# Reordering the per-slot schedule of the ScalarE, VectorE and TensorE streams in a four-layer cross-attention kernel

A Trainium2 kernel in raw Bass, reviewed for correctness before it was run.

## The reference

~~~python
import numpy as np
import jax
import jax.numpy as jnp
def _softmax(x, axis=-1):
    return jax.nn.softmax(x, axis=axis)
def _gelu(x):
    return jax.nn.gelu(x, approximate=True)
def _silu(x):
    return jax.nn.silu(x)
def _sigmoid(x):
    return jax.nn.sigmoid(x)
def _layernorm(x, axis=-1, eps=1e-05):
    m = jnp.mean(x, axis=axis, keepdims=True)
    v = jnp.var(x, axis=axis, keepdims=True)
    return (x - m) / jnp.sqrt(v + eps)
def _scatter_add(tgt, idx, src, axis=0):
    return tgt.at[idx].add(src)
def _segment_sum(src, seg, n):
    return jax.ops.segment_sum(src, seg, n)
kernel_name = 'mk_xattn_seq_d4_seqx_r8_1eadba'
def setup_inputs(seed: int=0):
    np.random.seed(seed)
    _w = jnp.asarray
    def _rec_inputs():
        import jax
        import jax.numpy as jnp
        _rk = jax.random.key(seed)
        x = 7.22e-05 + 1 * jax.random.normal(jax.random.fold_in(_rk, 1), (64, 128, 128), jnp.float32)
        _lenS = 128 - jax.random.randint(jax.random.fold_in(_rk, 7), (64,), 0, max(1, 128 // 4) + 1, jnp.int32)
        _lenS2 = 77 - jax.random.randint(jax.random.fold_in(_rk, 8), (64,), 0, max(1, 77 // 4) + 1, jnp.int32)
        _ctx_2048P = jax.random.normal(jax.random.fold_in(_rk, 11), (64, 16, 256), jnp.float32)
        _ctx_2048c = jax.random.dirichlet(jax.random.fold_in(_rk, 511), 0.3 * jnp.ones((16,), jnp.float32), (64, 77))
        _ctx_2048t = jnp.einsum('bsk,bkd->bsd', _ctx_2048c, _ctx_2048P)
        _ctx_2048t = _ctx_2048t * jax.lax.rsqrt(jnp.mean(jnp.square(_ctx_2048t)) + 1e-12) * 0.953939
        ctx_2048 = -1.39393e-06 + 0.999914 * (_ctx_2048t + 0.3 * jax.random.normal(jax.random.fold_in(_rk, 611), (64, 77, 256), jnp.float32))
        _validS = jnp.arange(128)[None, :] < _lenS[:, None]
        _validS2 = jnp.arange(77)[None, :] < _lenS2[:, None]
        _causal = jnp.tril(jnp.ones((128, 128), dtype=bool))
        mask_S_fk1 = jnp.where(_validS[0], 1.0, 0.0).astype(jnp.float32)
        mask_S_fk0 = jnp.where(_validS[0], 0.0, 1.0).astype(jnp.float32)
        return (x, ctx_2048, mask_S_fk1, mask_S_fk0)
    x, ctx_2048, mask_S_fk1, mask_S_fk0 = _rec_inputs()
    def _L0_xattn_setup():
        import jax, jax.numpy as jnp
        import numpy as np
        D_MODEL = 128
        N_HEADS = 16
        N_KV_HEADS = 4
        HEAD_DIM = D_MODEL // N_HEADS
        SPEAKER_DIM = 256
        EPS = 1e-05
        def rmsnorm(x, w, eps=EPS):
            xf = x.astype(jnp.float32)
            inv = jax.lax.rsqrt(jnp.mean(xf * xf, axis=-1, keepdims=True) + eps)
            return (xf * inv).astype(x.dtype) * w
        key = jax.random.key(seed)
        ks = jax.random.split(key, 7)
        B, T, S = (4, 256, 64)
        x = jax.random.normal(ks[0], (B, T, D_MODEL), dtype=jnp.float32)
        cond = jax.random.normal(ks[1], (B, S, SPEAKER_DIM), dtype=jnp.float32)
        sq = 0.02
        wq = jax.random.normal(ks[2], (D_MODEL, N_HEADS * HEAD_DIM), dtype=jnp.float32) * sq
        wk = jax.random.normal(ks[3], (SPEAKER_DIM, N_KV_HEADS * HEAD_DIM), dtype=jnp.float32) * sq
        wv = jax.random.normal(ks[4], (SPEAKER_DIM, N_KV_HEADS * HEAD_DIM), dtype=jnp.float32) * sq
        wo = jax.random.normal(ks[5], (N_HEADS * HEAD_DIM, D_MODEL), dtype=jnp.float32) * sq
        norm_w = jnp.ones((D_MODEL,), dtype=jnp.float32)
        return {'x': x, 'cond': cond, 'wq': wq, 'wk': wk, 'wv': wv, 'wo': wo, 'norm_w': norm_w}
    _L0_xattn_all = _L0_xattn_setup()
    _L0_xattn_in = {k: v for k, v in _L0_xattn_all.items() if k in ('wq', 'wk', 'wv', 'wo', 'norm_w')}
    del _L0_xattn_all
    def _L1_xattn_setup():
        import jax, jax.numpy as jnp
        import numpy as np
        HEADS = 16
        HEAD_DIM = 64
        SUPPRESS = 20.0
        key = jax.random.key(seed)
        ks = jax.random.split(key, 8)
        B, HW, C, T, CT = (8, 512, 128, 77, 256)
        inner = HEADS * HEAD_DIM
        scale = 0.02
        return {'hidden_states': jax.random.normal(ks[0], (B, HW, C), jnp.float32), 'encoder_hidden_states': jax.random.normal(ks[1], (B, T, CT), jnp.float32), 'mask_A': (jax.random.uniform(ks[2], (HW,)) > 0.5).astype(jnp.float32), 'mask_B': (jax.random.uniform(ks[3], (HW,)) > 0.5).astype(jnp.float32), 'Wq': jax.random.normal(ks[4], (C, inner), jnp.float32) * scale, 'Wk': jax.random.normal(ks[5], (CT, inner), jnp.float32) * scale, 'Wv': jax.random.normal(ks[6], (CT, inner), jnp.float32) * scale, 'Wo': jax.random.normal(ks[7], (inner, C), jnp.float32) * scale, 'bo': jnp.zeros((C,), jnp.float32), 'token_indices_A': jnp.array([2, 3], dtype=jnp.int64), 'token_indices_B': jnp.array([5, 6], dtype=jnp.int64)}
    _L1_xattn_all = _L1_xattn_setup()
    _L1_xattn_in = {k: v for k, v in _L1_xattn_all.items() if k in ('Wq', 'Wk', 'Wv', 'Wo', 'bo', 'token_indices_A', 'token_indices_B')}
    del _L1_xattn_all
    def _L2_xattn_setup():
        import jax, jax.numpy as jnp
        import numpy as np
        D_MODEL = 128
        N_HEADS = 16
        N_KV_HEADS = 4
        HEAD_DIM = D_MODEL // N_HEADS
        SPEAKER_DIM = 256
        EPS = 1e-05
        def rmsnorm(x, w, eps=EPS):
            xf = x.astype(jnp.float32)
            inv = jax.lax.rsqrt(jnp.mean(xf * xf, axis=-1, keepdims=True) + eps)
            return (xf * inv).astype(x.dtype) * w
        key = jax.random.key(seed)
        ks = jax.random.split(key, 7)
        B, T, S = (4, 256, 64)
        x = jax.random.normal(ks[0], (B, T, D_MODEL), dtype=jnp.float32)
        cond = jax.random.normal(ks[1], (B, S, SPEAKER_DIM), dtype=jnp.float32)
        sq = 0.02
        wq = jax.random.normal(ks[2], (D_MODEL, N_HEADS * HEAD_DIM), dtype=jnp.float32) * sq
        wk = jax.random.normal(ks[3], (SPEAKER_DIM, N_KV_HEADS * HEAD_DIM), dtype=jnp.float32) * sq
        wv = jax.random.normal(ks[4], (SPEAKER_DIM, N_KV_HEADS * HEAD_DIM), dtype=jnp.float32) * sq
        wo = jax.random.normal(ks[5], (N_HEADS * HEAD_DIM, D_MODEL), dtype=jnp.float32) * sq
        norm_w = jnp.ones((D_MODEL,), dtype=jnp.float32)
        return {'x': x, 'cond': cond, 'wq': wq, 'wk': wk, 'wv': wv, 'wo': wo, 'norm_w': norm_w}
    _L2_xattn_all = _L2_xattn_setup()
    _L2_xattn_in = {k: v for k, v in _L2_xattn_all.items() if k in ('wq', 'wk', 'wv', 'wo', 'norm_w')}
    del _L2_xattn_all
    def _L3_xattn_setup():
        import jax, jax.numpy as jnp
        import numpy as np
        HEADS = 16
        HEAD_DIM = 64
        SUPPRESS = 20.0
        key = jax.random.key(seed)
        ks = jax.random.split(key, 8)
        B, HW, C, T, CT = (8, 512, 128, 77, 256)
        inner = HEADS * HEAD_DIM
        scale = 0.02
        return {'hidden_states': jax.random.normal(ks[0], (B, HW, C), jnp.float32), 'encoder_hidden_states': jax.random.normal(ks[1], (B, T, CT), jnp.float32), 'mask_A': (jax.random.uniform(ks[2], (HW,)) > 0.5).astype(jnp.float32), 'mask_B': (jax.random.uniform(ks[3], (HW,)) > 0.5).astype(jnp.float32), 'Wq': jax.random.normal(ks[4], (C, inner), jnp.float32) * scale, 'Wk': jax.random.normal(ks[5], (CT, inner), jnp.float32) * scale, 'Wv': jax.random.normal(ks[6], (CT, inner), jnp.float32) * scale, 'Wo': jax.random.normal(ks[7], (inner, C), jnp.float32) * scale, 'bo': jnp.zeros((C,), jnp.float32), 'token_indices_A': jnp.array([2, 3], dtype=jnp.int64), 'token_indices_B': jnp.array([5, 6], dtype=jnp.int64)}
    _L3_xattn_all = _L3_xattn_setup()
    _L3_xattn_in = {k: v for k, v in _L3_xattn_all.items() if k in ('Wq', 'Wk', 'Wv', 'Wo', 'bo', 'token_indices_A', 'token_indices_B')}
    del _L3_xattn_all
    return {'x': x, 'ctx_2048': ctx_2048, 'mask_S_fk1': mask_S_fk1, 'mask_S_fk0': mask_S_fk0, 'L0_xattn_wq': _L0_xattn_in['wq'], 'L0_xattn_wk': _L0_xattn_in['wk'], 'L0_xattn_wv': _L0_xattn_in['wv'], 'L0_xattn_wo': _L0_xattn_in['wo'], 'L0_xattn_norm_w': _L0_xattn_in['norm_w'], 'L1_xattn_Wq': _L1_xattn_in['Wq'], 'L1_xattn_Wk': _L1_xattn_in['Wk'], 'L1_xattn_Wv': _L1_xattn_in['Wv'], 'L1_xattn_Wo': _L1_xattn_in['Wo'], 'L1_xattn_bo': _L1_xattn_in['bo'], 'L1_xattn_token_indices_A': _L1_xattn_in['token_indices_A'], 'L1_xattn_token_indices_B': _L1_xattn_in['token_indices_B'], 'L2_xattn_wq': _L2_xattn_in['wq'], 'L2_xattn_wk': _L2_xattn_in['wk'], 'L2_xattn_wv': _L2_xattn_in['wv'], 'L2_xattn_wo': _L2_xattn_in['wo'], 'L2_xattn_norm_w': _L2_xattn_in['norm_w'], 'L3_xattn_Wq': _L3_xattn_in['Wq'], 'L3_xattn_Wk': _L3_xattn_in['Wk'], 'L3_xattn_Wv': _L3_xattn_in['Wv'], 'L3_xattn_Wo': _L3_xattn_in['Wo'], 'L3_xattn_bo': _L3_xattn_in['bo'], 'L3_xattn_token_indices_A': _L3_xattn_in['token_indices_A'], 'L3_xattn_token_indices_B': _L3_xattn_in['token_indices_B']}
def reference(x, ctx_2048, mask_S_fk1, mask_S_fk0, L0_xattn_wq, L0_xattn_wk, L0_xattn_wv, L0_xattn_wo, L0_xattn_norm_w, L1_xattn_Wq, L1_xattn_Wk, L1_xattn_Wv, L1_xattn_Wo, L1_xattn_bo, L1_xattn_token_indices_A, L1_xattn_token_indices_B, L2_xattn_wq, L2_xattn_wk, L2_xattn_wv, L2_xattn_wo, L2_xattn_norm_w, L3_xattn_Wq, L3_xattn_Wk, L3_xattn_Wv, L3_xattn_Wo, L3_xattn_bo, L3_xattn_token_indices_A, L3_xattn_token_indices_B):
    import jax
    import jax.numpy as jnp
    def _L0_xattn_ref(x, cond, wq, wk, wv, wo, norm_w):
        import jax, jax.numpy as jnp
        import numpy as np
        D_MODEL = 128
        N_HEADS = 16
        N_KV_HEADS = 4
        HEAD_DIM = D_MODEL // N_HEADS
        SPEAKER_DIM = 256
        EPS = 1e-05
        def rmsnorm(x, w, eps=EPS):
            xf = x.astype(jnp.float32)
            inv = jax.lax.rsqrt(jnp.mean(xf * xf, axis=-1, keepdims=True) + eps)
            return (xf * inv).astype(x.dtype) * w
        B, T, _ = x.shape
        S = cond.shape[1]
        n_rep = N_HEADS // N_KV_HEADS
        residual = x
        xn = rmsnorm(x, norm_w)
        q = (xn @ wq).reshape(B, T, N_HEADS, HEAD_DIM)
        k = (cond @ wk).reshape(B, S, N_KV_HEADS, HEAD_DIM)
        v = (cond @ wv).reshape(B, S, N_KV_HEADS, HEAD_DIM)
        qg = q.reshape(B, T, N_KV_HEADS, n_rep, HEAD_DIM)
        scale = 1.0 / np.sqrt(HEAD_DIM).astype(np.float32)
        scores = jnp.einsum('btgrd,bsgd->bgrts', qg, k) * scale
        attn = jax.nn.softmax(scores.astype(jnp.float32), axis=-1).astype(q.dtype)
        out = jnp.einsum('bgrts,bsgd->btgrd', attn, v).reshape(B, T, N_HEADS * HEAD_DIM)
        return residual + out @ wo
    def _L1_xattn_ref(hidden_states, encoder_hidden_states, mask_A, mask_B, Wq, Wk, Wv, Wo, bo, token_indices_A, token_indices_B):
        import jax, jax.numpy as jnp
        import numpy as np
        HEADS = 16
        HEAD_DIM = 64
        SUPPRESS = 20.0
        B, HW, C = hidden_states.shape
        T = encoder_hidden_states.shape[1]
        residual = hidden_states
        q = hidden_states @ Wq
        k = encoder_hidden_states @ Wk
        v = encoder_hidden_states @ Wv
        q = q.reshape(B, HW, HEADS, HEAD_DIM).transpose(0, 2, 1, 3)
        k = k.reshape(B, T, HEADS, HEAD_DIM).transpose(0, 2, 1, 3)
        v = v.reshape(B, T, HEADS, HEAD_DIM).transpose(0, 2, 1, 3)
        scale = HEAD_DIM ** (-0.5)
        logits = jnp.einsum('bhqd,bhkd->bhqk', q, k) * scale
        suppress_A_in = 1.0 - mask_A
        suppress_B_in = 1.0 - mask_B
        col_bias = jnp.zeros((HW, T), logits.dtype)
        col_bias = col_bias.at[:, token_indices_A].set((-SUPPRESS * suppress_A_in)[:, None])
        col_bias = col_bias.at[:, token_indices_B].set((-SUPPRESS * suppress_B_in)[:, None])
        logits = logits + col_bias[None, None, :, :]
        probs = jax.nn.softmax(logits, axis=-1)
        out = jnp.einsum('bhqk,bhkd->bhqd', probs, v)
        out = out.transpose(0, 2, 1, 3).reshape(B, HW, HEADS * HEAD_DIM)
        out = out @ Wo + bo
        out = out + residual
        return out
    def _L2_xattn_ref(x, cond, wq, wk, wv, wo, norm_w):
        import jax, jax.numpy as jnp
        import numpy as np
        D_MODEL = 128
        N_HEADS = 16
        N_KV_HEADS = 4
        HEAD_DIM = D_MODEL // N_HEADS
        SPEAKER_DIM = 256
        EPS = 1e-05
        def rmsnorm(x, w, eps=EPS):
            xf = x.astype(jnp.float32)
            inv = jax.lax.rsqrt(jnp.mean(xf * xf, axis=-1, keepdims=True) + eps)
            return (xf * inv).astype(x.dtype) * w
        B, T, _ = x.shape
        S = cond.shape[1]
        n_rep = N_HEADS // N_KV_HEADS
        residual = x
        xn = rmsnorm(x, norm_w)
        q = (xn @ wq).reshape(B, T, N_HEADS, HEAD_DIM)
        k = (cond @ wk).reshape(B, S, N_KV_HEADS, HEAD_DIM)
        v = (cond @ wv).reshape(B, S, N_KV_HEADS, HEAD_DIM)
        qg = q.reshape(B, T, N_KV_HEADS, n_rep, HEAD_DIM)
        scale = 1.0 / np.sqrt(HEAD_DIM).astype(np.float32)
        scores = jnp.einsum('btgrd,bsgd->bgrts', qg, k) * scale
        attn = jax.nn.softmax(scores.astype(jnp.float32), axis=-1).astype(q.dtype)
        out = jnp.einsum('bgrts,bsgd->btgrd', attn, v).reshape(B, T, N_HEADS * HEAD_DIM)
        return residual + out @ wo
    def _L3_xattn_ref(hidden_states, encoder_hidden_states, mask_A, mask_B, Wq, Wk, Wv, Wo, bo, token_indices_A, token_indices_B):
        import jax, jax.numpy as jnp
        import numpy as np
        HEADS = 16
        HEAD_DIM = 64
        SUPPRESS = 20.0
        B, HW, C = hidden_states.shape
        T = encoder_hidden_states.shape[1]
        residual = hidden_states
        q = hidden_states @ Wq
        k = encoder_hidden_states @ Wk
        v = encoder_hidden_states @ Wv
        q = q.reshape(B, HW, HEADS, HEAD_DIM).transpose(0, 2, 1, 3)
        k = k.reshape(B, T, HEADS, HEAD_DIM).transpose(0, 2, 1, 3)
        v = v.reshape(B, T, HEADS, HEAD_DIM).transpose(0, 2, 1, 3)
        scale = HEAD_DIM ** (-0.5)
        logits = jnp.einsum('bhqd,bhkd->bhqk', q, k) * scale
        suppress_A_in = 1.0 - mask_A
        suppress_B_in = 1.0 - mask_B
        col_bias = jnp.zeros((HW, T), logits.dtype)
        col_bias = col_bias.at[:, token_indices_A].set((-SUPPRESS * suppress_A_in)[:, None])
        col_bias = col_bias.at[:, token_indices_B].set((-SUPPRESS * suppress_B_in)[:, None])
        logits = logits + col_bias[None, None, :, :]
        probs = jax.nn.softmax(logits, axis=-1)
        out = jnp.einsum('bhqk,bhkd->bhqd', probs, v)
        out = out.transpose(0, 2, 1, 3).reshape(B, HW, HEADS * HEAD_DIM)
        out = out @ Wo + bo
        out = out + residual
        return out
    x = _L0_xattn_ref(x, ctx_2048, L0_xattn_wq, L0_xattn_wk, L0_xattn_wv, L0_xattn_wo, L0_xattn_norm_w)
    x = _L1_xattn_ref(x, ctx_2048, mask_S_fk1, mask_S_fk0, L1_xattn_Wq, L1_xattn_Wk, L1_xattn_Wv, L1_xattn_Wo, L1_xattn_bo, L1_xattn_token_indices_A, L1_xattn_token_indices_B)
    x = _L2_xattn_ref(x, ctx_2048, L2_xattn_wq, L2_xattn_wk, L2_xattn_wv, L2_xattn_wo, L2_xattn_norm_w)
    x = _L3_xattn_ref(x, ctx_2048, mask_S_fk1, mask_S_fk0, L3_xattn_Wq, L3_xattn_Wk, L3_xattn_Wv, L3_xattn_Wo, L3_xattn_bo, L3_xattn_token_indices_A, L3_xattn_token_indices_B)
    return x
_drawn_inputs = setup_inputs
def setup_inputs(seed=0):
    import zlib
    import numpy as np
    out = dict(_drawn_inputs(seed))
    spreads = {'L0_xattn_norm_w': (1.0, 0.6),
     'L1_xattn_bo': (0.0, 0.1),
     'L2_xattn_norm_w': (1.0, 0.6),
     'L3_xattn_bo': (0.0, 0.1)}
    factors = {'mask_S_fk1': 8.0,
     'mask_S_fk0': 8.0,
     'L0_xattn_wq': 8.0,
     'L0_xattn_wk': 8.0,
     'L1_xattn_Wq': 8.0,
     'L1_xattn_Wk': 8.0,
     'L2_xattn_wq': 8.0,
     'L2_xattn_wk': 8.0,
     'L3_xattn_Wq': 8.0,
     'L3_xattn_Wk': 8.0}
    for name, (base, spread) in spreads.items():
        noise = np.random.default_rng([zlib.crc32(name.encode()), seed]).standard_normal(out[name].shape)
        drawn = base * np.exp(spread * noise) if base else spread * noise
        out[name] = jnp.asarray(drawn.astype(out[name].dtype))
    for name, factor in factors.items():
        out[name] = (out[name] * factor).astype(out[name].dtype)
    return out
~~~

## The kernel before

This version passed the check below.

Parts that the change does not touch are left out, as marked.

~~~python
from contextlib import ExitStack
import numpy as np
import concourse.bass as bass
from concourse import mybir
ALU = mybir.AluOpType
ACT = mybir.ActivationFunctionType
AX_X = mybir.AxisListType.X
F32 = mybir.dt.float32
F16 = mybir.dt.float16
BF16 = mybir.dt.bfloat16
I32 = mybir.dt.int32
P = 128
H = 16
EPS = 1e-5
SUPPRESS = 20.0
STREAMS = 4
LAYERS = 4
SLOTS = STREAMS * LAYERS
PLACES = [0, 3, 8, 11]
ITEMS = [next((st, la, int(2 * st + PLACES[la] >= SLOTS)) for st in range(STREAMS) for la in range(LAYERS)
              if (2 * st + PLACES[la]) % SLOTS == j) for j in range(SLOTS)]
HI, LO = 0, 1
def build(nc, x_d, ctx_d, mask_a_d, mask_b_d, gqa_w, mha_w, out_d):
    B, T, D = x_d.shape
    S, C = ctx_d.shape[1:]
    KC = C // P
    GD = D // H
    KVG = gqa_w[0]["wk"].shape[1] // GD
    R = H // KVG
    INNER = mha_w[0]["Wq"].shape[1]
    MD = INNER // H
    NOC = INNER // P
    HPC = P // MD
    HS = H * S
    BANK = 512
    NIT = B // STREAMS
    TAIL = max(j for j in range(SLOTS) if ITEMS[j][2]) + 4
    assert T == P and D == P and GD * R * 4 == P and HS <= 3 * BANK
    W_GQA = 16.0
    W_M = 16.0
    W_V = 64.0
    W_P = 4096.0
    MHA_SCALE = float(MD) ** -0.5 / W_M
    Y_SCALE = 1.0 / (W_V * W_V)
    SS_MUL = GD * W_GQA ** 4 / D
    SS_ADD = GD * W_GQA ** 4 * EPS
# ... lines 47 to 60 left out
    HEADS_G = BANK // S
    G_CHUNKS = [(h, min(H, h + HEADS_G)) for h in range(0, H, HEADS_G)]
    V_CHUNKS = [(n, n + BANK) for n in range(0, INNER, BANK)]
    HEADS_O = 6
    HALF = H // 2
# ... lines 66 to 68 left out
    NG = len(G_CHUNKS)
# ... lines 70 to 73 left out
    PER_ITEM = {
# ... lines 75 to 116 left out
    with ExitStack() as ctx:
        def sb(name, shape, dt):
            return ctx.enter_context(nc.sbuf_tensor(name, shape, dt))
        def ps(name, shape):
            return ctx.enter_context(nc.psum_tensor(name, shape, F32))
        def sem(name):
            return ctx.enter_context(nc.semaphore(name))
# ... lines 124 to 206 left out
        V_COL = KVG * S
        X_IN, Y_GQA = slice(0, T), slice(P, 2 * P)
        X_RES = slice(2 * P, 2 * P + D)
        SS_COL = HS + 64
# ... lines 211 to 229 left out
        NB = len(prep_banks)
        NTQ = NOC // 4
        NTK = NOC * KC // 4
        NMM = H * KC // 4
        PREP = NTQ + NTK + NMM
        block = ctx.enter_context(nc.Block())
        @block.sync
        def _(sp):
# ... lines 238 to 270 left out
            def turn(it, j, part, half):
# ... lines 272 to 278 left out
                if exists(it, j - 1):
                    sp.wait_ge(sems[name], at(name, it, j - 1, 16))
                    sp.nop(nofuse=True)
                hs = slice(half * HALF, (half + 1) * HALF)
                sp.dma_start(p_t[j % 2][:, x, hs, :], p_s[j % 2][:, x, hs, :].rearrange("p h s -> p (h s)"), transpose=True).then_inc(sems[name], 16)
            def turn_out(it, j):
                for x, part in ((HI, "hi"), (LO, "lo")):
# ... lines 286 to 323 left out
        def _(pool):
# ... lines 325 to 360 left out
            def slot(it, j):
# ... lines 362 to 368 left out
                if exists(it, j):
                    for k in range(2):
                        hs = slice(k * HALF, (k + 1) * HALF)
                        pool.wait_ge(sems["p_hi"], at("p_hi", it, j, k + 1))
                        pool.tensor_tensor(p_s[par][:, LO, hs, 0:S], probs[:, hs, :], p_s[par][:, HI, hs, 0:S], ALU.subtract).then_inc(sems["p_lo"], 1)
                if is_gqa(j):
                    if exists(it, e) and (layer(e) == 0 or exists(it, u)):
                        x_parts(it, e)
                    if exists(it, p):
                        pool.wait_ge(sems["o_hi"], at("o_hi", it, p, 1))
                        pool.tensor_tensor(o_s[:, LO, :], o_n, o_s[:, HI, :], ALU.subtract).then_inc(sems["o_lo"], 1)
            for j in range(-2, SLOTS):
                slot(0, j)
            with pool.Fori(1, NIT - 1) as it:
                for j in range(SLOTS):
                    slot(it, j)
            for j in range(SLOTS):
                slot(NIT - 1, j)
            for j in range(TAIL):
                slot(NIT, j)
        @block.scalar
        def _(act):
            def high(out, in_, scale):
                return act.activation(out, in_, ACT.Copy, scale=scale)
            def split_out(n):
                act.wait_ge(load_vo, 32 * (n + 1))
                high(wv_m[n][:, HI], st_wv, W_V).then_inc(split_vo, 1)
                high(wo_m[n][:, HI], st_wo, W_V).then_inc(split_vo, 1)
            def fold_high(n):
                for c in range(NMM):
                    k = n * PREP + NTQ + NTK + c
                    act.wait_ge(prep_raw, k + 1)
                    high(m_w[n][:, HI].rearrange("p h k c -> p (h k c)")[:, c * BANK:(c + 1) * BANK], prep_banks[k % NB], W_M).then_inc(prep_hi, 1)
            split_out(0)
            fold_high(0)
            act.wait_ge(load_small, 16 * SMALL_LOADS)
            act.wait_ge(dve_ready, 1)
            for n in range(2):
                high(wq_r[n][:, HI], st_gq[:, n, :].rearrange("p (g a e) -> p g a e", g=KVG, a=1).to_broadcast([P, KVG, 4, R * GD]), W_GQA).then_inc(split_gqa, 1)
                for kc in range(KC):
                    high(wk_r[n][:, HI, kc], st_gk[:, n, kc, :].rearrange("p (g a e) -> p g a e", g=KVG, a=1).to_broadcast([P, KVG, 4 * R, GD]), W_GQA).then_inc(split_gqa, 1)
                high(wv_g[n][:, HI], st_gv[:, n, :, :], W_V).then_inc(split_gqa, 1)
                high(wo_g[n][:, HI], st_go[:, n, :], W_V).then_inc(split_gqa, 1)
            split_out(1)
            fold_high(1)
            def turn_context(it, j):
                act.wait_ge(sems["ct_raw"], at("ct_raw", it, j, 1))
                high(ctx_t[stream(j)][:, HI], ring_t[:, 1, 0:KC * S].rearrange("p (k s) -> p k s", s=S), 1.0).then_inc(sems["ct_hi"], 1)
            def context_chunk(it, j, fam, k):
                b = bank_of(j, fam, k)
                act.wait_ge(sems[fam + "_raw"], at(fam + "_raw", it, j, k + 1))
                if is_gqa(j):
                    if not (isinstance(it, int) and at("kb", it, j, 0) == 0):
                        act.wait_ge(sems["kb"], at("kb", it, j, 0))
                    high(k_rep[:, :, :], ring_c[:, b, 0:KVG * S].rearrange("p (g s) -> p g s", s=S), 1.0)
                    ins = high(v_gqa[j // 2 % 2][0:S, :, HI, 0:GD], ring_c[0:S, b, V_COL:V_COL + KVG * GD].rearrange("p (g d) -> p g d", d=GD), 1.0)
                elif fam == "ctx":
                    h0, h1 = G_CHUNKS[k]
                    ins = high(g_s[:, HI, h0 * S:h1 * S], ring_c[:, b, 0:(h1 - h0) * S], 1.0)
                else:
                    n0, n1 = V_CHUNKS[k]
                    ins = high(v_mha[j // 2 % 2][0:S, HI, n0 // MD:n1 // MD, 0:MD], ring_c[0:S, b, :].rearrange("p (h d) -> p h d", d=MD), 1.0)
                ins.then_inc(sems[fam + "_hi"], 1)
            def exponentials(it, j):
                r = j // 2 % 2
                if is_gqa(j):
                    act.wait_ge(sems["rstd"], at("rstd", it, j, 1))
                if not (isinstance(it, int) and at("p_lo", it, j, 0) == 0):
                    act.wait_ge(sems["p_lo"], at("p_lo", it, j, 0))
                for k in range(2):
                    hs = slice(k * HALF, (k + 1) * HALF)
                    act.wait_ge(sems["s_sub"], at("s_sub", it, j, k + 1))
                    act.activation(probs[:, hs, :], shifted[:, hs, :], ACT.Exp, bias=log_w[:, :],
                                   scale=rstd[:, r:r + 1] if is_gqa(j) else MHA_SCALE).then_inc(sems["p_exp"], 1)
                for k in range(2):
                    hs = slice(k * HALF, (k + 1) * HALF)
                    act.wait_ge(sems["p_exp"], at("p_exp", it, j, k + 1))
                    if k == 0 and exists(it, j - 2):
                        for name in ("hi0", "hi1", "lo0", "lo1"):
                            act.wait_ge(sems["turned_" + name], at("turned_" + name, it, j - 2, 16))
                    high(p_s[j % 2][:, HI, hs, 0:S], probs[:, hs, :], 1.0).then_inc(sems["p_hi"], 1)
            def slot(it, j):
                c, p, e, u = j + 1, j - 1, j + 2, j - 3
                mine = [a for a in chunks(j) if exists(it, a[0])]
                if is_gqa(j):
                    if exists(it, u) and layer(u) == LAYERS - 1:
                        act.wait_ge(sems["xr_raw"], at("xr_raw", it, u, 1))
                        if layer(e) == 0 and exists(it, e):
                            act.wait_ge(sems["ct_raw"], at("ct_raw", it, e, 1))
                        high(x_res[:, :], ring_t[:, 1, X_RES], 1.0).then_inc(sems["xr"], 1)
                    if layer(e) == 0 and exists(it, e):
                        turn_context(it, e)
                    for a in mine[:1]:
                        context_chunk(it, *a)
                    if exists(it, j):
                        exponentials(it, j)
                    for a in mine[1:]:
                        context_chunk(it, *a)
                    if exists(it, p):
                        act.wait_ge(sems["o_norm"], at("o_norm", it, p, 2))
                        if exists(it, p - 2):
                            for part in ("hi", "lo"):
                                act.wait_ge(sems["turned_o_" + part], at("turned_o_" + part, it, p - 2, 16))
                        high(o_s[:, HI, :], o_n, 1.0).then_inc(sems["o_hi"], 1)
                    return
                if exists(it, c):
                    context_chunk(it, c, "ctx", 0)
                if exists(it, j):
                    exponentials(it, j)
                if exists(it, c):
                    act.wait_ge(sems["q_raw"], at("q_raw", it, c, 1))
                    high(q_rep[:, :, :], ring_t[:, 1, :].rearrange("p (g t) -> p g t", t=T), 1.0).then_inc(sems["q_hi"], 1)
                if exists(it, j):
                    context_chunk(it, j, "cv", 0)
                if exists(it, p):
                    act.wait_ge(sems["ot_raw"], at("ot_raw", it, p, 1))
                    high(o_tg[:, HI, :], ring_t[:, 0, 0:T], 1.0).then_inc(sems["ot_hi"], 1)
                if exists(it, j):
                    context_chunk(it, j, "cv", 1)
            for j in range(-2, SLOTS):
                slot(0, j)
            with act.Fori(1, NIT - 1) as it:
                for j in range(SLOTS):
                    slot(it, j)
            for j in range(SLOTS):
                slot(NIT - 1, j)
            for j in range(TAIL):
                slot(NIT, j)
        @block.vector
        def _(dve):
            def low(out, in_, scale, hi):
                return dve.scalar_tensor_tensor(out=out, in0=in_, scalar=scale, in1=hi, op0=ALU.mult, op1=ALU.subtract)
            steps = [0]
            def step(ins):
                steps[0] += 1
                ins.then_inc(dve_step, 1)
                dve.wait_ge(dve_step, steps[0])
            def turned_weights(n):
                for c in range(NTQ + NTK):
                    k = n * PREP + c
                    dve.wait_ge(prep_raw, k + 1)
                    dst = (wq_t if c < NTQ else wk_t).rearrange("p a b -> p (a b)")
                    o = (c if c < NTQ else c - NTQ) * BANK
                    dve.tensor_copy(dst[:, o:o + BANK], prep_banks[k % NB]).then_inc(prep_free, 1)
            def fold_low(n):
                for c in range(NMM):
                    k = n * PREP + NTQ + NTK + c
                    dve.wait_ge(prep_hi, n * NMM + c + 1)
                    part = slice(c * BANK, (c + 1) * BANK)
                    low(m_w[n][:, LO].rearrange("p h k c -> p (h k c)")[:, part], prep_banks[k % NB], W_M,
                        m_w[n][:, HI].rearrange("p h k c -> p (h k c)")[:, part]).then_inc(prep_free, 1)
            def split_out(n):
                dve.wait_ge(split_vo, 2 * (n + 1))
                low(wv_m[n][:, LO], st_wv, W_V, wv_m[n][:, HI]).then_inc(vo_free, 1)
                low(wo_m[n][:, LO], st_wo, W_V, wo_m[n][:, HI]).then_inc(vo_free, 1)
            def selectors():
                step(dve.tensor_copy(part_f[:, 0:1], part_i[:, :]))
                step(dve.tensor_scalar(head_i[:, :], part_i[:, :], int(np.log2(GD)), R - 1, ALU.logical_shift_right, ALU.bitwise_and))
                step(dve.tensor_copy(part_f[:, 1:2], head_i[:, :]))
                for r in range(R):
                    step(dve.tensor_scalar(head_mask[:, r:r + 1], part_f[:, 1:2], float(r), None, ALU.is_equal))
                for k in range(3):
                    step(dve.tensor_scalar(row_sel[:, k:k + 1], part_f[0:6, 0:1], float(k), None, ALU.is_equal))
                    step(dve.tensor_scalar(row_sel[:, 4:5], part_f[0:6, 0:1], float(k + 3), None, ALU.is_equal))
                    step(dve.tensor_tensor(row_sel[:, k:k + 1], row_sel[:, k:k + 1], row_sel[:, 4:5], ALU.add))
                step(dve.tensor_scalar(row_sel[:, 3:4], part_f[0:6, 0:1], 3.0, None, ALU.is_lt))
                tok_flat = tok_f[:, :, :].rearrange("p a b -> p (a b)")
                wrap_flat = tok_w[:, :, :].rearrange("p a b -> p (a b)")
# ... lines 537 to 561 left out
            def split_gqa_weights():
                NSPLIT = 3 + KC
# ... lines 564 to 587 left out
            def turn_context(it, j):
                st = stream(j)
                dve.wait_ge(sems["ct_hi"], at("ct_hi", it, j, 1))
                low(ctx_t[st][:, LO], ring_t[:, 1, 0:KC * S].rearrange("p (k s) -> p k s", s=S), 1.0, ctx_t[st][:, HI]).then_inc(sems["ct_lo"], 1)
            def context_chunk(it, j, fam, k):
                b = bank_of(j, fam, k)
                dve.wait_ge(sems[fam + "_hi"], at(fam + "_hi", it, j, k + 1))
# ... lines 595 to 603 left out
                else:
                    n0, n1 = V_CHUNKS[k]
                    v, hs = v_mha[j // 2 % 2], slice(n0 // MD, n1 // MD)
                    ins = low(v[0:S, LO, hs, 0:MD], ring_c[0:S, b, :].rearrange("p (h d) -> p h d", d=MD), 1.0, v[0:S, HI, hs, 0:MD])
                ins.then_inc(sems[fam + "_lo"], 1)
            def spread_keys(it, j):
                dve.wait_ge(sems["ctx_lo"], at("ctx_lo", it, j, 1))
                for r in range(R):
                    ins = dve.tensor_scalar(k_bd[:, :, r, :], k_rep[:, :, :], head_mask[:, r:r + 1], None, ALU.mult)
                ins.then_inc(sems["kb"], 1)
            def normalise(it, j, k):
                dve.wait_ge(sems["o_raw"], at("o_raw", it, j, k + 1))
                if is_gqa(j):
                    o = so_flat[:, 0:H * 2 * (GD + 1)].rearrange("p (h a d) -> p h a d", a=2, d=GD + 1)
                    r = den_r[:, 0:H].unsqueeze(2)
                    dst, width = o_ng[:, :].rearrange("p (h d) -> p h d", d=GD), [P, H, GD]
                    den = o[:, :, HI, GD:GD + 1]
                    dve.reciprocal(r, den)
                    dve.tensor_copy(dst, o[:, :, LO, 0:GD]).then_inc(sems["o_rcp"], 1)
                    dve.wait_ge(sems["o_rcp"], at("o_rcp", it, j, 1))
                    dve.tensor_tensor(dst, dst, o[:, :, HI, 0:GD], ALU.add).then_inc(sems["o_rcp"], 1)
                    dve.wait_ge(sems["o_rcp"], at("o_rcp", it, j, 2))
                    dve.tensor_tensor(dst, dst, r.to_broadcast(width), ALU.mult).then_inc(sems["o_norm"], 1)
                    return
                else:
                    b0, nb, nh = ((0, 2, HEADS_O), (2, 1, H - 2 * HEADS_O))[k]
                    o = so[:, b0:b0 + nb, 0:nh * (MD + 1)].rearrange("p b (h d) -> p b h d", d=MD + 1)
                    h0 = b0 * HEADS_O
                    r = den_r[:, h0:h0 + nb * nh].rearrange("p (b h a) -> p b h a", h=nh, a=1)
                    dst = o_n[:, h0 * MD:(h0 + nb * nh) * MD].rearrange("p (b h d) -> p b h d", h=nh, d=MD)
                    num, den, width = o[:, :, :, 0:MD], o[:, :, :, MD:MD + 1], [P, nb, nh, MD]
                    if k == 0 and exists(it, j - 2):
                        dve.wait_ge(sems["o_lo"], at("o_lo", it, j - 2, 1))
                dve.reciprocal(r, den).then_inc(sems["o_rcp"], 1)
                dve.wait_ge(sems["o_rcp"], at("o_rcp", it, j, k + 1))
                dve.tensor_tensor(dst, num, r.to_broadcast(width), ALU.mult).then_inc(sems["o_norm"], 1)
            def first_x(it, j):
                dve.wait_ge(sems["x_in"], at("x_in", it, j, 1))
                dve.tensor_copy(x_f[stream(j)][:, :], ring_t[:, 0, X_IN]).then_inc(sems["xg_f32"], 1)
            def finish(it, p):
                st = stream(p)
                if is_gqa(p):
                    dve.wait_ge(sems["yg_raw"], at("yg_raw", it, p, 1))
                else:
                    dve.wait_ge(sems["ym_raw"], at("ym_raw", it, p, 1))
                if layer(p) == LAYERS - 1:
                    dve.wait_ge(sems["xr"], at("xr", it, p, 1))
                    dve.wait_ge(stored[st], 16 * (round_of(it, p) + 1))
                    dve.scalar_tensor_tensor(out=y_out[st][:, :], in0=misc[:, 0:D], scalar=Y_SCALE, in1=x_res[:, :],
                                             op0=ALU.mult, op1=ALU.add).then_inc(sems["out"], 1)
                    return
                y, base = ring_t[:, 0, Y_GQA], x_f[st]
                if not is_gqa(p):
                    dve.wait_ge(sems["xb"], at("xb", it, p, 1))
                    y, base = misc[:, 0:T], x_b[st]
                dve.scalar_tensor_tensor(out=x_f[st][:, :], in0=y, scalar=Y_SCALE, in1=base[:, :],
                                         op0=ALU.mult, op1=ALU.add).then_inc(sems[x_sem(following(p), "f32")], 1)
            def softmax_shift(it, j):
                r = j // 2 % 2
                halves = [slice(k * HALF, (k + 1) * HALF) for k in range(2)]
                for k, hs in enumerate(halves):
                    dve.wait_ge(sems["s_raw"], at("s_raw", it, j, k + 1))
                    if is_gqa(j) and k == 0:
                        dve.tensor_scalar(ms[:, r:r + 1], so_flat[:, SS_COL:SS_COL + 1], SS_MUL, SS_ADD, ALU.mult, ALU.add).then_inc(sems["ms"], 1)
                    dve.tensor_reduce(row_max[:, hs], s_view[:, hs, :], AX_X, ALU.max).then_inc(sems["s_max"], 1)
                for k, hs in enumerate(halves):
                    dve.wait_ge(sems["s_max"], at("s_max", it, j, k + 1))
                    if k == 0 and not (isinstance(it, int) and at("p_exp", it, j, 0) == 0):
                        dve.wait_ge(sems["p_exp"], at("p_exp", it, j, 0))
                    dve.tensor_tensor(shifted[:, hs, :], s_view[:, hs, :], row_max[:, hs].unsqueeze(2).to_broadcast([P, HALF, S]),
                                      ALU.subtract).then_inc(sems["s_sub"], 1)
            def slot(it, j):
                c, p, o, e, u = j + 1, j - 1, j - 2, j + 2, j - 3
                mine = [a for a in chunks(j) if exists(it, a[0])]
                if exists(it, j):
                    softmax_shift(it, j)
                if is_gqa(j):
                    if exists(it, o):
                        finish(it, o)
                    if layer(e) == 0 and exists(it, e):
                        first_x(it, e)
                        turn_context(it, e)
                    for a in mine[:1]:
                        context_chunk(it, *a)
                    if exists(it, u):
                        finish(it, u)
                    if exists(it, p):
                        normalise(it, p, 0)
                        normalise(it, p, 1)
                    for a in mine[1:]:
                        context_chunk(it, *a)
                    return
                if exists(it, c):
                    context_chunk(it, c, "ctx", 0)
                if exists(it, p):
                    normalise(it, p, 0)
                if exists(it, c):
                    spread_keys(it, c)
                    dve.wait_ge(sems["q_hi"], at("q_hi", it, c, 1))
                    low(q_rep[64:128], ring_t[64:128, 1, :].rearrange("p (g t) -> p g t", t=T), 1.0, q_rep[64:128]).then_inc(sems["q_lo"], 1)
                if exists(it, j):
                    context_chunk(it, j, "cv", 0)
                if exists(it, p):
                    dve.wait_ge(sems["ot_hi"], at("ot_hi", it, p, 1))
                    low(o_tg[:, LO, :], ring_t[:, 0, 0:T], 1.0, o_tg[:, HI, :]).then_inc(sems["ot_lo"], 1)
                if exists(it, j):
                    context_chunk(it, j, "cv", 1)
            for j in range(-2, SLOTS):
                slot(0, j)
            with dve.Fori(1, NIT - 1) as it:
                for j in range(SLOTS):
                    slot(it, j)
            for j in range(SLOTS):
                slot(NIT - 1, j)
            for j in range(TAIL):
                slot(NIT, j)
        @block.tensor
        def _(pe):
            def split_product(out, terms):
                passes = [(a[x], b[y]) for a, b in terms for x, y in ((HI, HI), (HI, LO), (LO, HI))]
                for n, (a, b) in enumerate(passes):
                    ins = pe.matmul(out, a, b, start=(n == 0), stop=(n == len(passes) - 1))
                return ins
            def hl(f):
                return f(HI), f(LO)
            pe.wait_ge(ident_ready, 1)
            for n in range(2):
                pe.wait_ge(load_qk, 32 * (n + 1))
                k = n * PREP
                blocks = [(st_wq[:, c * P:(c + 1) * P]) for c in range(NOC)]
                blocks += [(st_wk[:, kc, c * P:(c + 1) * P]) for c in range(NOC) for kc in range(KC)]
                for q in range(0, len(blocks), 4):
                    if k >= NB:
                        pe.wait_ge(prep_free, k - NB + 1)
                    for m in range(4):
                        ins = pe.transpose(prep_banks[k % NB][:, m * P:(m + 1) * P], blocks[q + m], ident[:, :])
                    ins.then_inc(prep_raw, 1)
                    k += 1
                pe.wait_ge(prep_free, n * PREP + NTQ + NTK)
                for q in range(0, H * KC, 4):
                    if k >= NB:
                        pe.wait_ge(prep_free, k - NB + 1)
                    for m in range(4):
                        place, kc = divmod(q + m, KC)
                        r, pair = place // NOC * MD, place % NOC
                        ins = pe.matmul(prep_banks[k % NB][:, m * P:(m + 1) * P], wk_t[r:r + MD, pair, kc * P:(kc + 1) * P],
                                        wq_t[r:r + MD, pair, :], start=True, stop=True)
                    ins.then_inc(prep_raw, 1)
                    k += 1
            pe.wait_ge(prep_free, 2 * PREP)
            pe.wait_ge(vo_free, 4)
            pe.wait_ge(consts_pool, CONSTS)
            pe.wait_ge(dve_ready, 1 + 2 * (KVG + KC * KVG + 2))
            pe.wait_ge(dve_step, DVE_STEPS)
            def turn_context(it, j):
                st = stream(j)
                pe.wait_ge(load_c[st], 16 * (round_of(it, j) + 1))
                for kc in range(KC):
                    ins = pe.transpose(ring_t[:, 1, kc * S:(kc + 1) * S], ctx_nat[st][:, kc * P:(kc + 1) * P], ident[0:S, 0:S])
                ins.then_inc(sems["ct_raw"], 1)
            def turn_x(it, j):
                st = stream(j)
                pe.wait_ge(load_x[st], 16 * (round_of(it, j) + 1))
                pe.transpose(ring_t[:, 0, X_IN], x_nat[st][:, :], ident[:, :]).then_inc(sems["x_in"], 1)
            def context_chunk(it, j, fam, k):
                st, n = stream(j), layer(j) // 2
                b = bank_of(j, fam, k)
                if layer(j) == 0:
                    pe.wait_ge(sems["ct_lo"], at("ct_lo", it, j, 1))
# ... lines 773 to 793 left out
            def values(it, j, k):
# ... lines 795 to 799 left out
                for part in ("hi", "lo"):
                    pe.wait_ge(sems[f"turned_{part}{k}"], at(f"turned_{part}{k}", it, j, 16))
                for h in range(k * HALF, (k + 1) * HALF):
                    if is_gqa(j):
                        v, o = v_gqa[j // 2 % 2][:, h // R], h * 2 * (GD + 1)
# ... lines 805 to 812 left out
            def turn_o(it, j):
                pe.wait_ge(sems["o_norm"], at("o_norm", it, j, 1))
                pe.transpose(ring_t[:, 0, 0:T], o_ng[:, :], ident[:, :]).then_inc(sems["ot_raw"], 1)
            def output(it, j):
                n = layer(j) // 2
                if is_gqa(j):
                    pe.wait_ge(sems["ot_lo"], at("ot_lo", it, j, 1))
                    split_product(ring_t[:, 0, Y_GQA], [(hl(lambda i: wo_g[n][:, i, :]), hl(lambda i: o_tg[:, i, :]))]).then_inc(sems["yg_raw"], 1)
                    return
                if exists(it, j - 2):
                    name, item = ("out", j - 2) if layer(j - 2) == LAYERS - 1 else ("xg_f32", following(j - 2))
                    pe.wait_ge(sems[name], at(name, it, item, 1))
                for part in ("hi", "lo"):
                    pe.wait_ge(sems["turned_o_" + part], at("turned_o_" + part, it, j, 16))
                terms = [(hl(lambda i: wo_m[n][:, i, c, :]), hl(lambda i: o_t[:, i, c, :])) for c in range(NOC)]
                if layer(j) == LAYERS - 1:
                    terms = [(b, a) for a, b in terms]
                split_product(misc[:, 0:P], terms).then_inc(sems["ym_raw"], 1)
            def scores(it, j):
                st, n = stream(j), layer(j) // 2
                if exists(it, j - 2):
                    pe.wait_ge(sems["o_norm"], at("o_norm", it, j - 2, n_o[layer(j - 2)]))
                if is_gqa(j):
                    pe.wait_ge(sems["sq"], at("sq", it, j, 1))
                    pe.matmul(so_flat[:, SS_COL:SS_COL + 1], x_sq[st][:, :], ones[:, :], start=True, stop=True)
                    pe.wait_ge(sems["kb"], at("kb", it, j, 1))
                    pe.wait_ge(sems["q_lo"], at("q_lo", it, j, 1))
                    kb = k_bd[:, :, :, :].rearrange("p g r s -> p (g r s)")
                    for g in range(KVG):
                        a = g * R * S
                        while a < (g + 1) * R * S:
                            e = min((g + 1) * R * S, (a // BANK + 1) * BANK)
                            ins = pe.matmul(so_flat[:, a:e], q_rep[:, g, :], kb[:, a:e], start=True, stop=True)
                            a = e
                    ins.then_inc(sems["s_raw"], 2)
                else:
                    pe.wait_ge(sems["xm_lo"], at("xm_lo", it, j, 1))
                    pe.wait_ge(sems["ctx_lo"], at("ctx_lo", it, j, len(G_CHUNKS)))
                    ind = bias_r[n][:, :, :].rearrange("p h s -> p (h s)")
                    for a in range(0, HS, BANK):
                        if a == 2 * BANK:
                            ins.then_inc(sems["s_raw"], 1)
                        e = min(HS, a + BANK)
                        pe.matmul(so_flat[:, a:e], bias_l[:, :], ind[:, a:e], start=True, stop=False)
                        for x, y in ((HI, HI), (HI, LO), (LO, HI)):
                            ins = pe.matmul(so_flat[:, a:e], x_s[st][:, x, :], g_s[:, y, a:e], start=False, stop=(x == LO))
                    ins.then_inc(sems["s_raw"], 1)
            def queries(it, j):
                st, n = stream(j), layer(j) // 2
                pe.wait_ge(sems["xg_lo"], at("xg_lo", it, j, 1))
                for g in range(KVG):
                    ins = split_product(ring_t[:, 1, g * T:(g + 1) * T],
                                        [(hl(lambda i: wq_r[n][:, i, g].rearrange("p a d -> p (a d)")), hl(lambda i: x_s[st][:, i, :]))])
                ins.then_inc(sems["q_raw"], 1)
            def slot(it, j):
                c, p, o, e, u = j + 1, j - 1, j - 2, j + 2, j - 3
                mine = [a for a in chunks(j) if exists(it, a[0])]
                if exists(it, j):
                    scores(it, j)
                if is_gqa(j):
                    if exists(it, o):
                        pe.wait_ge(sems["ot_lo"], at("ot_lo", it, o, 1))
                    if exists(it, u) and layer(u) == LAYERS - 1:
                        pe.wait_ge(sems["xb"], at("xb", it, u, 1))
                        if exists(it, u - 2) and layer(u - 2) == LAYERS - 1:
                            pe.wait_ge(sems["xr"], at("xr", it, u - 2, 1))
                        pe.transpose(ring_t[:, 1, X_RES], x_b[stream(u)][:, :], ident[:, :]).then_inc(sems["xr_raw"], 1)
                    if layer(e) == 0 and exists(it, e):
                        turn_x(it, e)
                        turn_context(it, e)
                    for a in mine[:1]:
                        context_chunk(it, *a)
                    if exists(it, o):
                        output(it, o)
                    if exists(it, u):
                        output(it, u)
                else:
                    if exists(it, c):
                        context_chunk(it, c, "ctx", 0)
                    if exists(it, j):
                        context_chunk(it, j, "cv", 0)
                if exists(it, p):
                    if exists(it, j):
                        pe.wait_ge(sems["s_sub"], at("s_sub", it, j, 2))
                    values(it, p, 0)
                    values(it, p, 1)
                if is_gqa(j):
                    for a in mine[1:]:
                        context_chunk(it, *a)
                    return
                if exists(it, c):
                    if exists(it, j - 4) and layer(j - 4) == LAYERS - 1:
                        pe.wait_ge(sems["xr"], at("xr", it, j - 4, 1))
                    queries(it, c)
                if exists(it, j):
                    context_chunk(it, j, "cv", 1)
                if exists(it, p):
                    turn_o(it, p)
            for j in range(-2, SLOTS):
                slot(0, j)
            with pe.Fori(1, NIT - 1) as it:
                for j in range(SLOTS):
                    slot(it, j)
            for j in range(SLOTS):
                slot(NIT - 1, j)
            for j in range(TAIL):
                slot(NIT, j)
CONSTS = 15
ARENA = 11484
SMALL_LOADS = 20
DVE_STEPS = 52
_GQA = ("wq", "wk", "wv", "wo", "norm_w")
_MHA = {"Wq": "Wq", "Wk": "Wk", "Wv": "Wv", "Wo": "Wo", "bo": "bo",
        "tok_a": "token_indices_A", "tok_b": "token_indices_B"}
def kernel(**inputs):
    import numpy as _np
    import concourse.bacc as _bacc
    from concourse import mybir as _mybir
    from concourse.bass_utils import run_bass_kernel_spmd as _run
    nc = _bacc.Bacc("TRN2", target_bir_lowering=False, num_devices=1)
    arrays = {}
    def given(name):
        a = _np.ascontiguousarray(inputs[name])
        arrays[f"in_{name}_dram"] = a
        return nc.dram_tensor(f"in_{name}_dram", a.shape, _mybir.dt.from_np(a.dtype), kind="ExternalInput").ap()
    x, ctx = given("x"), given("ctx_2048")
    mask_a, mask_b = given("mask_S_fk1"), given("mask_S_fk0")
    gqa = [{k: given(f"L{n}_xattn_{k}") for k in _GQA} for n in (0, 2)]
    mha = [{k: given(f"L{n}_xattn_{v}") for k, v in _MHA.items()} for n in (1, 3)]
    out = nc.dram_tensor("out_0_dram", x.shape, _mybir.dt.float32, kind="ExternalOutput").ap()
    build(nc, x, ctx, mask_a, mask_b, gqa, mha, out)
    r = _run(nc, [arrays], core_ids=[0])
    return r.results[0]["out_0_dram"]
~~~

## The change

The change moves independent work into places where an engine would otherwise wait. A second context chunk runs before the exponentials and the attention-value products, and each half of the exponentials is rounded to its high part as soon as it is ready. The key spreading comes before the normalisation. The MHA output projection and its residual step go to the end of the even slots, so that normalisation and the next values start sooner.

~~~diff
--- before.py
+++ after.py
@@ -439,10 +439,8 @@
                     hs = slice(k * HALF, (k + 1) * HALF)
                     act.wait_ge(sems["s_sub"], at("s_sub", it, j, k + 1))
                     act.activation(probs[:, hs, :], shifted[:, hs, :], ACT.Exp, bias=log_w[:, :],
                                    scale=rstd[:, r:r + 1] if is_gqa(j) else MHA_SCALE).then_inc(sems["p_exp"], 1)
-                for k in range(2):
-                    hs = slice(k * HALF, (k + 1) * HALF)
                     act.wait_ge(sems["p_exp"], at("p_exp", it, j, k + 1))
                     if k == 0 and exists(it, j - 2):
                         for name in ("hi0", "hi1", "lo0", "lo1"):
                             act.wait_ge(sems["turned_" + name], at("turned_" + name, it, j - 2, 16))
@@ -457,13 +455,13 @@
                             act.wait_ge(sems["ct_raw"], at("ct_raw", it, e, 1))
                         high(x_res[:, :], ring_t[:, 1, X_RES], 1.0).then_inc(sems["xr"], 1)
                     if layer(e) == 0 and exists(it, e):
                         turn_context(it, e)
-                    for a in mine[:1]:
+                    for a in mine[:2]:
                         context_chunk(it, *a)
                     if exists(it, j):
                         exponentials(it, j)
-                    for a in mine[1:]:
+                    for a in mine[2:]:
                         context_chunk(it, *a)
                     if exists(it, p):
                         act.wait_ge(sems["o_norm"], at("o_norm", it, p, 2))
                         if exists(it, p - 2):
@@ -682,24 +680,24 @@
                         finish(it, o)
                     if layer(e) == 0 and exists(it, e):
                         first_x(it, e)
                         turn_context(it, e)
-                    for a in mine[:1]:
+                    for a in mine[:2]:
+                        context_chunk(it, *a)
+                    if exists(it, p):
+                        normalise(it, p, 0)
+                        normalise(it, p, 1)
+                    for a in mine[2:]:
                         context_chunk(it, *a)
                     if exists(it, u):
                         finish(it, u)
-                    if exists(it, p):
-                        normalise(it, p, 0)
-                        normalise(it, p, 1)
-                    for a in mine[1:]:
-                        context_chunk(it, *a)
                     return
                 if exists(it, c):
                     context_chunk(it, c, "ctx", 0)
+                    spread_keys(it, c)
                 if exists(it, p):
                     normalise(it, p, 0)
                 if exists(it, c):
-                    spread_keys(it, c)
                     dve.wait_ge(sems["q_hi"], at("q_hi", it, c, 1))
                     low(q_rep[64:128], ring_t[64:128, 1, :].rearrange("p (g t) -> p g t", t=T), 1.0, q_rep[64:128]).then_inc(sems["q_lo"], 1)
                 if exists(it, j):
                     context_chunk(it, j, "cv", 0)
@@ -883,10 +881,10 @@
                     for a in mine[:1]:
                         context_chunk(it, *a)
                     if exists(it, o):
                         output(it, o)
-                    if exists(it, u):
-                        output(it, u)
+                    for a in mine[1:2]:
+                        context_chunk(it, *a)
                 else:
                     if exists(it, c):
                         context_chunk(it, c, "ctx", 0)
                     if exists(it, j):
@@ -896,10 +894,12 @@
                         pe.wait_ge(sems["s_sub"], at("s_sub", it, j, 2))
                     values(it, p, 0)
                     values(it, p, 1)
                 if is_gqa(j):
-                    for a in mine[1:]:
+                    for a in mine[2:]:
                         context_chunk(it, *a)
+                    if exists(it, u):
+                        output(it, u)
                     return
                 if exists(it, c):
                     if exists(it, j - 4) and layer(j - 4) == LAYERS - 1:
                         pe.wait_ge(sems["xr"], at("xr", it, j - 4, 1))
~~~

## The check

The check is the build for the chip, then a run in the instruction-level simulator with its race detector on. The run must end, and the outputs must be finite and agree with the reference within bounds. The ways it can end:

A. it passes
B. a data race: two accesses to the same memory (SBUF, PSUM or DRAM) that nothing orders, a PSUM bank conflict among them
C. a semaphore race: a wait that different increments can meet, or an increment or clear that is not ordered with a wait and can change what the wait sees
D. deadlock or hang: instructions wait on each other for ever, whether the build finds the cycle, the simulator stops, or the run times out
E. NaN or inf turns up in an output or on the way
F. wrong values: finite, but they differ from the reference by more than the check allows
G. a read of memory that was never written or still holds another tile's data, or an access out of bounds
H. the build refuses the kernel: no space, an operand or instruction that the hardware rules do not allow, or a check of the builder such as low-precision accumulation
I. the chip stops the program with an error

## The review, before the run

Items sit at `PLACES = [0, 3, 8, 11]`. Even slots are GQA and odd slots are MHA. Only slot 1 (stream 3, layer 3) has lag 1, so `TAIL` is 5. In an even slot j, `p` is j-1, `u` is j-3, and the item two before `u` was finished in slot j-2.

**Checked and found safe**
- Exponentials: the copy into `p_s` still follows `act.wait_ge(sems["p_exp"], ... k + 1)`. The four `turned_` waits still come before the first write of `p_s[j % 2]`. Counts per item are unchanged at two `p_exp` and two `p_hi`.
- Ring of context chunks: PE, ACT and DVE all keep the order ctx0, ctx1, ctx2, so raw/hi/lo counts keep their meaning. PE's ctx1 now precedes `values`; its bank was last drained by DVE at the end of the previous odd slot.
- `g_s`: its last reader, `scores(j-1)`, precedes ctx0 on PE, so ctx1 may be earlier too.
- `spread_keys`: it waits on `ctx_lo`, which DVE has just raised. `k_bd` was last read by scores whose `s_raw` DVE has already awaited.
- `misc`: `output(u)` waits on `out` or `xg_f32` of the item two before, so the later `finish(u)` is covered.
- Deadlock: `finish(u)` needs `output(u)`, which follows `values(p)` and ctx2 on PE. Those need turns from earlier slots and the ctx0 `ctx_lo`, which DVE raises earlier. Pool's `x_parts(e)` waits longer, but its `p_lo(j)` is already done. No cycle appears.
- Shapes, dtypes and arithmetic are untouched.

**Least trusted: `x_res`**
It is a single buffer. ACT writes it with `high(x_res[:, :], ring_t[:, 1, X_RES], 1.0)`, and DVE reads it in `finish` through `in1=x_res[:, :]`. ACT has no direct wait on `out` before rewriting it.

Before, the order was implied. DVE ran `finish(u)` and then `normalise(p)`, and ACT ended the slot on `act.wait_ge(sems["o_norm"], at("o_norm", it, p, 2))`. That wait covered the read. Now `finish(u)` comes after `normalise`, so `o_norm` says nothing about it.

In full trips another chain rescues it. In the following odd slot ACT's `exponentials` waits on `s_sub`, which DVE raises after `finish(u)`.

The drain, `for j in range(TAIL)` with trip `NIT`, has no such item after slot 2:
- Slot 0: item 13 finishes. Slot 1 still has item 1, so `s_sub` orders ACT.
- Slot 2: DVE runs `normalise(1)` and then `finish(15)`, which reads `x_res`. ACT's only wait on DVE there is for `o_norm` of item 1, which is raised before that read.
- Slot 3: item 3 does not exist in this trip, so ACT does nothing.
- Slot 4: ACT waits for `xr_raw` of item 1 and overwrites `x_res`.

PE raises that `xr_raw` after waiting on `xb` of item 1 and `xr` of item 15. The latter is ACT's own earlier write, not DVE's read. PE's wait on `out` of item 15 sits in `output(1)`, after the transpose. `xb` of item 1 should come from slot 0 work on Pool. So DVE's read for item 15 and ACT's write for item 1 have no path between them. ACT's long `o_s` copy probably keeps them apart in time, but that is not an order.

**Second doubt: `o_t`**
`output(u)` reads the turned output, and `turn_out(p)` rewrites it two items later. Before, `output(u)` preceded `values(p)` on PE, so `o_norm(p)` and `o_hi(p)` implied that the read was over. Now it follows `values(p)` and ctx2. Unless the part of `turn_out` left out waits on `ym_raw`, the SP DMA may overwrite `o_t` under the matmuls in every trip.

Both doubts are of the same kind: a wait that was implied by program order no longer covers the moved instruction. A detector that follows semaphores reports this even when the values come out right.

A 0.11, B 0.80, C 0.02, D 0.03, E 0.005, F 0.02, G 0.005, H 0.005, I 0.005
Forecast: B

## The result

The version failed with a data race.

~~~text
RaceCondition: Single-core race (core 0)
WRITE(x_res) without proper synchronization with prior op READ(x_res) which is DVE instruction #4464, but this WRITE is only synchronized with DVE instructions through #4463.
Prior Instruction I-6403 : DVE TensorScalarPtr wait:S[stored2]>=256 out=[dt.float32@y_out2_set:[[128, 128], [1, 128]]] in=[dt.float32@misc_set:[[512, 128], [1, 128]], 0.000244140625, dt.float32@x_res_set:[[128, 128], [1, 128]]] op0=AluOpType.mult reverse0=False op1=AluOpType.add reverse1=False apply_transpose=False is_tensor_scalar_addr=False is_scalar_tensor_tensor=True is_tensor_tensor_scan=False negate_second_output=False  update:S[out]++1
Current Instruction I-4415 : ACT Activation wait:S[xr_raw]>=64 out=[dt.float32@x_res_set:[[128, 128], [1, 128]]] in=[dt.float32@ring_t_set+768:[[1024, 128], [1, 128]], 0, 1, 0] func=ActivationFunctionType.Copy  update:S[xr]++1
~~~

## The repair

A later version passed the same check. Against the failing version:

~~~diff
--- before.py
+++ after.py
@@ -445,18 +445,20 @@
                         for name in ("hi0", "hi1", "lo0", "lo1"):
                             act.wait_ge(sems["turned_" + name], at("turned_" + name, it, j - 2, 16))
                     high(p_s[j % 2][:, HI, hs, 0:S], probs[:, hs, :], 1.0).then_inc(sems["p_hi"], 1)
             def slot(it, j):
                 c, p, e, u = j + 1, j - 1, j + 2, j - 3
                 mine = [a for a in chunks(j) if exists(it, a[0])]
                 if is_gqa(j):
                     if exists(it, u) and layer(u) == LAYERS - 1:
                         act.wait_ge(sems["xr_raw"], at("xr_raw", it, u, 1))
+                        if exists(it, u - 2) and layer(u - 2) == LAYERS - 1:
+                            act.wait_ge(sems["out"], at("out", it, u - 2, 1))
                         if layer(e) == 0 and exists(it, e):
                             act.wait_ge(sems["ct_raw"], at("ct_raw", it, e, 1))
                         high(x_res[:, :], ring_t[:, 1, X_RES], 1.0).then_inc(sems["xr"], 1)
                     if layer(e) == 0 and exists(it, e):
                         turn_context(it, e)
                     for a in mine[:2]:
                         context_chunk(it, *a)
                     if exists(it, j):
                         exponentials(it, j)
~~~

## Why

**The fault.** `x_res` is one buffer used by all four streams for their last layer. ACT writes it with `high(x_res[:, :], ring_t[:, 1, X_RES], 1.0)`. DVE reads it in `finish` through `in1=x_res[:, :]`. In the failing version nothing on ACT waits for `out`, the semaphore that the reading instruction raises.

Before the change the order was implied. In an even slot DVE ran `finish(it, u)` and then `normalise(it, p, 0)` and `normalise(it, p, 1)`. ACT's `act.wait_ge(sems["o_norm"], at("o_norm", it, p, 2))` in that slot therefore also covered the read. The change puts `finish(it, u)` behind `normalise`, so the same `o_norm` count no longer covers it.

**Why only one place fails.** With 64 batches and `STREAMS = 4`, `NIT` is 16. The layer-3 items are 11, 13, 15 and 1, and item 1 belongs to the next trip. ACT writes `x_res` for them in slots 14, 0, 2 and 4, and DVE reads it in the same slots. Between two neighbouring even slots of a full trip lies an odd slot. There DVE's `softmax_shift` raises `s_sub` after the read, and ACT's `exponentials` waits on it. That orders the next write.

The last trip, `for j in range(TAIL)` with `slot(NIT, j)`, keeps this only up to slot 2, because item 1 still runs in slot 1. The end goes as follows.

1. Slot 2: DVE runs `normalise(1)` and then `finish(15)`, which reads `x_res`. Item 15 is stream 2 of round 15, and 16 × 16 = 256 is the `S[stored2]>=256` of the message.
2. Slot 2: ACT waits for `o_norm` of item 1, raised just before that read.
3. Slot 3: item 3 does not exist in this trip, so no `s_sub` reaches ACT.
4. Slot 4: ACT waits for the last `xr_raw`, 4 × 16 = 64, which is the `S[xr_raw]>=64` of the message. Then it overwrites `x_res` for item 1.

PE raises that `xr_raw` after waits on `xb` of item 1 and `xr` of item 15. The second is ACT's own earlier write, not DVE's read. So ACT knows DVE up to #4463 and the read is #4464, one instruction too late. That #4463 is the last `o_norm` step of `normalise(1)` fits the code, but the message does not name it.

**The repair.** The two added lines make ACT wait for `at("out", it, u - 2, 1)` before it writes. `out` is raised by the very `scalar_tensor_tensor` that reads `x_res`, so the wait orders the end of the read before the write. This is a cure. It cannot wait on a later ACT step: `finish(u - 2)` runs two slots earlier, its one direct wait on ACT is `xr` of that item, already given, and the repaired version ran to the end. The condition `layer(u - 2) == LAYERS - 1` skips the new wait before the write for item 11, because item 9 is layer 1. The preceding read there is the one for item 1 in slot 4, long since covered by `s_sub`.

**Not involved.** The merged loop in `exponentials`, the `mine[:2]` split, the earlier `spread_keys` and the moved `output(it, u)` on PE all stay in the repaired version, which passes. Restoring DVE's old order should also bring back the implied order, but it was not run, and it may conflict with PE's new order.

**Not settled.** No output values of the failing run are shown, so it is open whether the read saw the wrong bytes.

## On a chip

The missing order is real on a chip: the Trainium skill's page "Trainium Architecture — The Big Picture" says that the engines run in parallel and synchronise only through semaphores. If ACT's write came first, the last round of stream 2 would be stored with stream 3's residual. By the code, `output(15)` and one further transpose on PE come before ACT's write, so the values may usually come out right, but only by timing; no chip run is shown.

## The review in hindsight

The review named the buffer, both items, both slots and the letter. The message names the buffer and the race, and its counts 256 and 64 fit the items and, through the code, the slots. The deciding step was "Now `finish(u)` comes after `normalise`, so `o_norm` says nothing about it." It was followed through the last trip, where "Slot 3: item 3 does not exist in this trip, so ACT does nothing" removes the `s_sub` that rescues the full trips.

Two remarks were weaker. The second doubt, that the SP DMA may overwrite `o_t` "in every trip", did not come true: the repaired version keeps the moved `output(it, u)` and passes. The lines that decide it are left out above, and the review made its doubt depend on them.

The remark that "ACT's long `o_s` copy probably keeps them apart in time" also leaves out PE's part. On PE the transpose that raises `xr_raw` for item 1 follows `output(15)`, whose `ym_raw` is one of the waits before DVE's read. Once `o_s` is done, the margin can shrink to little more than that transpose, or to less if the wait on `stored[st]` holds DVE back. Neither point touches the forecast.

## What to carry to other kernels

When an instruction is moved behind one that raises a semaphore, list every buffer that it reads and ask which waits on other engines covered that read only through program order. Follow the substitute path through the drain trips too, because items that no longer exist there take their semaphores with them. For a single buffer used again by several streams, check that its writer on another engine waits, directly or through a chain of semaphores, on the increment of every compute instruction that reads it, or of a later compute instruction or explicit drain on the same engine, unless a barrier that drains both engines stands between.
